# A change to a kernel

A Trainium2 kernel in raw Bass. Each change is traced through the code before it is run; then its result is given, and at the end why.

## The inputs

From the reference program:

~~~python
kernel_name = 'mk_prb_d1_jaxref_r2_e6e043'
_drawn_inputs = setup_inputs
def setup_inputs(seed: int=0):
    np.random.seed(seed)
    _w = jnp.asarray
    def _L0_attn_setup():
        import jax, jax.numpy as jnp
        import numpy as np
        BATCH, LENGTH = (2, 1024)
        D_INNER, D_STATE, DT_RANK = (512, 16, 64)
        DT_MIN, DT_MAX = (0.001, 0.1)
        key = jax.random.key(seed)
        k0, k1, k2, k3 = jax.random.split(key, 4)
        u = jax.random.normal(k0, (BATCH, LENGTH, D_INNER), dtype=jnp.float32)
        W_x = jax.random.normal(k1, (DT_RANK + 2 * D_STATE, D_INNER), dtype=jnp.float32) * 0.02
        W_dt = jax.random.normal(k2, (D_INNER, DT_RANK), dtype=jnp.float32) * DT_RANK ** (-0.5)
        dt = jnp.exp(jax.random.uniform(k3, (D_INNER,), dtype=jnp.float32) * (np.log(DT_MAX) - np.log(DT_MIN)) + np.log(DT_MIN))
        b_dt = dt + jnp.log(-jnp.expm1(-dt))
        log_A = jnp.log(jnp.tile(jnp.arange(1, D_STATE + 1, dtype=jnp.float32), (D_INNER, 1)))
        D_param = jnp.ones((D_INNER,), dtype=jnp.float32)
        return {'u': u, 'W_x': W_x, 'W_dt': W_dt, 'b_dt': b_dt, 'log_A': log_A, 'D_param': D_param}
    _L0_attn_in = _L0_attn_setup()
    def _L0_ffn_setup():
        import jax, jax.numpy as jnp
        import numpy as np
        FP8_E4M3_MAX = 448.0
        def fake_quant_fp8(t):
            amax = jnp.max(jnp.abs(t))
            scale = FP8_E4M3_MAX / jnp.maximum(amax, 1e-12)
            q = (t * scale).astype(jnp.float8_e4m3fn).astype(jnp.float32)
            return q / scale
        key = jax.random.key(seed)
        k1, k2, k3 = jax.random.split(key, 3)
        d_in, d_out = (512, 512)
        x = jax.random.normal(k1, (4, 4096, d_in), dtype=jnp.float32)
        weight = jax.random.normal(k2, (d_out, d_in), dtype=jnp.float32) * (1.0 / np.sqrt(d_in))
        bias = jax.random.normal(k3, (d_out,), dtype=jnp.float32) * 0.01
        return {'x': x, 'weight': weight, 'bias': bias}
    _L0_ffn_in = _L0_ffn_setup()
    _d = {'L0_attn_u': _L0_attn_in['u'], 'L0_attn_W_x': _L0_attn_in['W_x'], 'L0_attn_W_dt': _L0_attn_in['W_dt'], 'L0_attn_b_dt': _L0_attn_in['b_dt'], 'L0_attn_log_A': _L0_attn_in['log_A'], 'L0_attn_D_param': _L0_attn_in['D_param'], 'L0_ffn_weight': _L0_ffn_in['weight'], 'L0_ffn_bias': _L0_ffn_in['bias']}
    _x0 = _d['L0_attn_u']
    _d['L0_attn_u'] = jax.random.normal(jax.random.fold_in(jax.random.key(seed), 1), (32, 1024, 512), dtype=_x0.dtype)
    del _x0
    return _d
def setup_inputs(seed=0):
    import zlib
    import numpy as np
    out = dict(_drawn_inputs(seed))
    spreads = {'L0_attn_D_param': (1.0, 0.2)}
    factors = {'L0_attn_W_dt': 5.469, 'L0_attn_b_dt': 3.731, 'L0_attn_log_A': 4.382, 'L0_ffn_bias': 8.0}
    for name, (base, spread) in spreads.items():
        noise = np.random.default_rng([zlib.crc32(name.encode()), seed]).standard_normal(out[name].shape)
        drawn = base * np.exp(spread * noise) if base else spread * noise
        out[name] = jnp.asarray(drawn.astype(out[name].dtype))
    for name, factor in factors.items():
        out[name] = (out[name] * factor).astype(out[name].dtype)
    return out
~~~

## The kernel

This version passes the check below. Parts that the changes do not touch are left out, as marked.

~~~python
from contextlib import ExitStack
import concourse.bass as bass
from concourse import mybir
F32 = mybir.dt.float32
F32R = mybir.dt.float32r
BF16 = mybir.dt.bfloat16
U16 = mybir.dt.uint16
ALU = mybir.AluOpType
ACT = mybir.ActivationFunctionType
AX_X = mybir.AxisListType.X
P = 128
NC = 4
L = NC * P
D = 512
NS = 16
RANK = 64
BC0 = RANK
DIRECT = (3, 7, 11, 15)
TURNED = [n for n in range(NS) if n not in DIRECT]
NT = len(TURNED)
LAG = 3
NH = 4
EPS = 1e-5
FP8_MAX = 448.0
EXPONENT_HIGH = 0x7F80
ROUND = 1.5 * 2.0 ** 20
FP8_LEAST_NORMAL = 2.0 ** -6
NCREP = 4
DBL = [(4, 1), (4, 2), (4, 3), (4, 3)]
def misc_slots():
    slots = {(n, c): [] for n in range(NS) for c in range(NC)}
    def put(kind, name, places):
        for i, place in enumerate(places):
            slots[place].append((name if len(places) == 1 else f"{name}{i}", kind))
    for n in range(NS):
        put("p" if n == NS - 1 else "m", f"crep{(n + 1) % NS}", [(n, 0)])
        if n + 1 in DIRECT:
            put("m", f"brep{n + 1}", [(n, 1)])
    put("p", "xnT", [(3, 0), (3, 1), (3, 2), (3, 3)])
    put("p", "dbl", [DBL[0]])
    put("e", "yT", [(5, 1), (5, 2), (5, 3), (6, 0)])
    put("p", "pre", [(6, 1), (6, 2), (6, 3), (7, 0)])
    put("p", "BT", [(7, 1)])
    put("p", "duT", [(13, 1), (13, 2), (13, 3), (14, 0)])
    put("m", "ffn", [(14, 2), (14, 3), (15, 2), (15, 3)])
    return slots
SLOTS = misc_slots()
EARLY = ("crep", "brep")
ACT_LATE = 2
PROLOGUE = (["WxT", "WdtT", "wT0", "wT1", "wT2", "wT3", "amaxT", "amaxB"] + [f"xnT{i}" for i in range(NC)]
            + ["dbl", "BT"] + [f"pre{i}" for i in range(NC)] + [f"duT{i}" for i in range(NC)] + ["crep0"])
QUANTISE = [(0, 1), (0, 3), (1, 2)]
EPILOGUE = [f"yT{i}" for i in range(NC)]
def parts(name):
    what = name.rstrip("0123456789")
    return what, int(name[len(what):] or 0)
def ordered(kinds):
    return [name for n in range(NS) for c in range(NC) for name, kind in SLOTS[(n, c)] if kind in kinds]
BODY = {"first": ordered("mp"), "mid": ordered("emp"), "last": ordered("em")}
class MiscEvents:
    def __init__(self, chunks):
        self.chunks = chunks
        self.per = len(BODY["mid"])
        assert self.per % 2 == 0
        self.start = {"pro": 0, "first": len(PROLOGUE)}
        self.mid = len(PROLOGUE) + len(BODY["first"])
        self.start["mid"] = self.start["last"] = self.mid
        self.names = {"pro": PROLOGUE, "epi": EPILOGUE, **BODY}
        assert (self.per * (chunks - 2)) % 2 == 0
        self.start["epi"] = self.mid + len(BODY["last"])
    def at(self, kind, K, name):
        pos = self.start[kind] + self.names[kind].index(name)
        count = pos // 2 + 1
        if kind in ("mid", "last"):
            return pos % 2, (K - 1) * (self.per // 2) + count
        if kind == "epi":
            return pos % 2, (self.chunks - 2) * (self.per // 2) + count
        return pos % 2, count
def build(nc, u, W_x, W_dt, b_dt, log_A, D_param, weight, bias, out):
# ... lines 80 to 87 left out
    def chunk_of(dram, K):
        if isinstance(K, int):
            return dram[K]
        return dram[bass.ds(K, 1)].rearrange("o p i d -> p (o i) d")
    with ExitStack() as ctx:
        def sb(name, shape, dt=F32):
            return ctx.enter_context(nc.sbuf_tensor(name, shape, dt))
        def psum(name, shape, dt=F32):
            return ctx.enter_context(nc.psum_tensor(name, shape, dt))
        def sem(name):
            return ctx.enter_context(nc.semaphore(name))
        xt = sb("xt", [P, 2, NC, D])
        xnT = sb("xnT", [P, 2, NC, L])
        delta = sb("delta", [P, 2, NC, L])
        du = sb("du", [P, 2, NC, L])
        duT = sb("duT", [P, 2, NC, D])
        bchl = sb("bchl", [P, 2, L], F32R)
        BT = sb("BT", [P, 2, NC, NS])
        work = sb("work", [P, 4, NC, L])
        xn = expo = work[:, 0]
        scaled = logs = work[:, 1]
        yD = relu = work[:, 2]
        outt = onep = work[:, 3]
        xq = sb("xq", [P, NC, L], BF16)
        dbl = sb("dbl", [P, L])
        bT = sb("bT", [P, 2, NC, D])
        bdir = sb("bdir", [P, NC, L])
        avals = sb("avals", [P, NC, L])
        h = sb("h", [P, NH, NC, L])
        crep = sb("crep", [P, NCREP, L])
        state = sb("state", [P, NS, NC])
        one = sb("one", [P, NC])
# ... lines 120 to 125 left out
        Aneg = sb("Aneg", [P, NC, NS])
        bdt = sb("bdt", [P, NC])
        Dcol = sb("Dcol", [P, NC])
        bias_r = sb("bias_r", [2, D], F32R)
# ... lines 130 to 140 left out
        w_in = xt[:, 0]
        ones = duT[:, 1, 0, 0:P]
        pairs = duT[:, 1, 3, 0:32]
        bias2 = duT[0:2, 1, 1]
        bias_hi = duT[0:2, 1, 2]
# ... lines 146 to 148 left out
        Y = [psum(f"Y{c}", [P, L]) for c in range(NC)]
        BP = [psum(f"BP{j}", [P, L]) for j in range(2)]
        M = [psum(f"M{j}", [P, 512]) for j in range(2)]
# ... lines 152 to 174 left out
        relu_ready = sem("relu_ready")
        e_ready = sem("e_ready")
        logs_ready = sem("logs_ready")
        onep_ready = sem("onep_ready")
        sums_ready = sem("sums_ready")
        corr_ready = sem("corr_ready")
        delta_ready = sem("delta_ready")
        du_ready = sem("du_ready")
        duT_ready = sem("duT_ready")
        quant_steps = sem("quant_steps")
        shifted = sem("shifted")
        xq_ready = sem("xq_ready")
        bT_ready = sem("bT_ready")
        a_ready = sem("a_ready")
        b_ready = sem("b_ready")
        bdir_ready = sem("bdir_ready")
        scan_done = sem("scan_done")
# ... lines 192 to 198 left out
        stored = sem("stored")
        block = ctx.enter_context(nc.Block())
        def wait(eng, s, value):
            if isinstance(value, int) and value <= 0:
                return
            eng.wait_ge(s, value)
        def for_chunks(eng, body):
            body("first", 0, 0)
            with eng.Fori(0, (chunks - 2) // 2) as i:
                body("mid", i * 2 + 1, 1)
                body("mid", i * 2 + 2, 0)
            body("last", chunks - 1, 1)
        def events(kind, n, c):
            return [(name, k) for name, k in SLOTS[(n, c)] if name in BODY[kind]
                    and not (k == "e" and kind == "first") and not (k == "p" and kind == "last")]
        def turned_count(K, n):
            return K * (NT * NC) + NC * len([m for m in TURNED if m < n])
        @block.sync
        def _(sp):
            sp.dma_start(w_in, weight.rearrange("(j p) d -> p j d", p=P)).then_inc(consts_loaded, 16)
            sp.dma_start(Wx_in, W_x).then_inc(consts_loaded, 16)
            sp.dma_start(Wdt_in, W_dt.rearrange("(c p) r -> p c r", p=P)).then_inc(consts_loaded, 16)
            sp.dma_start(Aneg[:, :, :], log_A.rearrange("(c p) n -> p c n", p=P)).then_inc(consts_loaded, 16)
            with nc.allow_non_contiguous_dma(reason="two vectors of 512 numbers, a column for each block"):
                sp.dma_start(bdt[:, :], b_dt.rearrange("(c p) -> p c", p=P)).then_inc(consts_loaded, 16)
                sp.dma_start(Dcol[:, :], D_param.rearrange("(c p) -> p c", p=P)).then_inc(consts_loaded, 16)
            for r in range(2):
                sp.dma_start(duT[r:r + 1, 1, 1], bias.rearrange("(o d) -> o d", o=1)).then_inc(consts_loaded, 16)
            for j in range(4):
                sp.dma_start(work[:, j], chunk_of(x_dram, j)).then_inc(stat_x[j], 16)
            with sp.Fori(1, chunks // 4) as g:
                for j in range(4):
                    sp.wait_ge(stat_used, g * 4 + (j - 3))
                    sp.dma_start(work[:, j], chunk_of(x_dram, g * 4 + j)).then_inc(stat_x[j], 16)
            sp.wait_ge(weights_ready, 1)
            sp.dma_start(xt[:, 0], chunk_of(x_dram, 0)).then_inc(x_loaded[0], 16)
            def body(kind, K, q):
                if kind != "last":
                    wait(sp, x_used, K)
                    sp.dma_start(xt[:, 1 - q], chunk_of(x_dram, K + 1)).then_inc(x_loaded[1 - q], 16)
                if kind != "first":
                    sp.wait_ge(out_ready, K)
                    sp.dma_start(chunk_of(out_dram, K - 1), outt).then_inc(stored, 16)
            for_chunks(sp, body)
            sp.wait_ge(out_ready, chunks)
            sp.dma_start(chunk_of(out_dram, chunks - 1), outt).then_inc(stored, 16)
            sp.wait_ge(stored, 16 * chunks)
        @block.gpsimd
        def _(pool):
            g = nc.gpsimd
            g.memset(ident[:, :], 0.0)
            g.memset(pairs, 0.0)
            g.memset(one[:, :], 1.0)
            g.memset(ones, 1.0).then_inc(zeroed, 1)
            pool.wait_ge(zeroed, 1)
            g.affine_select(out=ident[:, :], in_=ident[:, :], compare_op=ALU.not_equal, fill=1.0, base=0,
                            pattern=[[-1, P]], channel_multiplier=1)
            g.affine_select(out=pairs, in_=pairs, compare_op=ALU.not_equal, fill=1.0, base=-BC0,
                            pattern=[[-1, 32]], channel_multiplier=1).then_inc(zeroed, 1)
            pool.wait_ge(zeroed, 2)
            g.affine_select(out=pairs, in_=pairs, compare_op=ALU.not_equal, fill=1.0, base=-BC0 - 32,
                            pattern=[[-1, 32]], channel_multiplier=1).then_inc(consts_ready, 1)
            def correct(Q):
                pool.wait_ge(onep_ready, Q + 1)
                pool.wait_ge(logs_ready, Q + 1)
                g.tensor_tensor(expo, expo, onep, ALU.subtract).then_inc(corr_ready, 1)
            def add_delta(Q, q):
                pool.wait_ge(sums_ready, Q + 1)
                pool.wait_ge(corr_ready, Q + 1)
                g.tensor_tensor(delta[:, q], relu, expo, ALU.add).then_inc(delta_ready, 1)
            def times_x(Q, q):
                pool.wait_ge(delta_ready, Q + 1)
                g.tensor_tensor(du[:, q], delta[:, q], xnT[:, q], ALU.mult).then_inc(du_ready, 1)
            def round_up(Q):
                pool.wait_ge(quant_steps, 3 * Q + 3)
                g.tensor_tensor(scaled, scaled, xq[:, :, :], ALU.add).then_inc(shifted, 1)
            def round_back(Q):
                pool.wait_ge(shifted, Q + 1)
                g.tensor_tensor(xq[:, :, :], scaled, xq[:, :, :], ALU.subtract).then_inc(xq_ready, 1)
            correct(0)
            add_delta(0, 0)
            times_x(0, 0)
            def body(kind, K, q):
                for n in range(NS):
                    step = K * NS + n
                    pool.wait_ge(scan_done, K * (NS * NC) + NC * (n + 1))
                    pool.wait_ge(crep_ready, step + 1)
                    hn = h[:, n % NH]
                    if q == 0:
                        g.tensor_tensor(state[:, n, :], hn[:, :, L - 1], one[:, :], ALU.mult).then_inc(state_saved, 1)
                        saved = K * (NS // 2) + n + 1
                        pool.wait_ge(state_saved, saved)
                    g.tensor_tensor(hn, hn, crep[:, n % NCREP].unsqueeze(1).to_broadcast([P, NC, L]),
                                    ALU.mult).then_inc(prod_done, 1)
                    if n == 1:
                        round_up(K)
                    if n == 3:
                        round_back(K)
                    if kind != "last":
                        if n == 8:
                            correct(K + 1)
                        if n == 10:
                            add_delta(K + 1, 1 - q)
                        if n == 11:
                            times_x(K + 1, 1 - q)
            for_chunks(pool, body)
        @block.scalar
        def _(act):
            a = nc.scalar
            def take(kind, K, name):
                bank, count = misc.at(kind, K, name)
                act.wait_ge(misc_ready[bank], count)
                return M[bank], misc_used[bank]
            def normalise(Q, q, i):
                if i == 0:
                    act.wait_ge(x_loaded[q], Q * 8 + (16 - 8 * q))
                t = Q * NC + i
                col = slice(t, t + 1) if isinstance(t, int) else bass.ds(t, 1)
                ins = a.activation(xn[:, i], xt[:, q, i], ACT.Identity, bias=nmr[:, col], scale=rstd[:, col])
                if i == NC - 1:
                    ins.then_inc(xn_ready, 1)
            def event(kind, K, name, Q, q):
                what, i = parts(name)
                if what not in ("crep", "xnT", "dbl", "BT", "pre", "duT"):
                    return
                bank, used = take(kind, K, name)
                if what == "crep":
                    wait(act, prod_done, Q * NS + i - NCREP + 1)
                    a.activation(crep[:, i % NCREP], bank[:, :], ACT.Copy).then_inc(crep_ready, 1)
                    act.wait_ge(crep_ready, Q * NS + i + 1)
                    act.sem_inc(used, 1)
                elif what == "xnT":
                    wait(act, y_taken, (Q - 2) * NC + i + 1)
                    a.activation(xnT[:, q, i], bank[:, :], ACT.Copy).then_inc(xnT_ready, 1)
                    act.wait_ge(xnT_ready, Q * NC + i + 1)
                    act.sem_inc(used, 1)
                elif what == "dbl":
                    a.activation(dbl[:, :], bank[:, :], ACT.Copy)
                    a.activation(bchl[BC0:P, q], bank[BC0:P, :], ACT.Copy).then_inc(dbl_ready, 1)
                    act.wait_ge(dbl_ready, Q + 1)
                    act.sem_inc(used, 1)
                elif what == "BT":
                    a.activation(BT[:, q], bank[:, :].rearrange("p (i m) -> p i m", i=NC)[:, :, BC0:BC0 + NS],
                                 ACT.Copy).then_inc(BT_ready, 1)
                    act.wait_ge(BT_ready, Q + 1)
                    act.sem_inc(used, 1)
                elif what == "pre":
                    a.activation(expo[:, i], bank[:, :], ACT.Abs, bias=bdt[:, i:i + 1])
                    a.activation(relu[:, i], bank[:, :], ACT.Relu, bias=bdt[:, i:i + 1]).then_inc(relu_ready, 1)
                    act.wait_ge(relu_ready, Q * NC + i + 1)
                    act.sem_inc(used, 1)
                elif what == "duT":
                    a.activation(duT[:, q, i], bank[:, :], ACT.Copy).then_inc(duT_ready, 1)
                    act.wait_ge(duT_ready, Q * NC + i + 1)
                    act.sem_inc(used, 1)
            def exponential(Q):
                act.wait_ge(relu_ready, NC * Q + NC)
                a.activation(expo, expo, ACT.Exp, scale=-1.0).then_inc(e_ready, 1)
            def logarithm(Q):
                act.wait_ge(e_ready, Q + 1)
                wait(act, xq_ready, Q)
                a.activation(logs, expo, ACT.Ln, bias=1.0).then_inc(logs_ready, 1)
            def make_bT(Q, q, n, i):
                if n in DIRECT:
                    return
                s = Q * NT + TURNED.index(n)
                if i == 0:
                    wait(act, b_ready, (s - 1) * NC)
                    if n == 0:
                        act.wait_ge(BT_ready, Q + 1)
                if n == 0:
                    act.wait_ge(duT_ready, NC * Q + i + 1)
                ins = a.activation(bT[:, TURNED.index(n) % 2, i], duT[:, q, i], ACT.Copy, scale=BT[:, q, i, n:n + 1])
                if i == NC - 1:
                    ins.then_inc(bT_ready, 1)
            act.wait_ge(consts_loaded, 16 * 8)
            a.activation(Aneg[:, :, :], Aneg[:, :, :], ACT.Exp).then_inc(A_exp, 1)
            act.wait_ge(std_asked, 1)
            a.activation(tmp2, tmp, ACT.Sqrt).then_inc(std_ready, 1)
            act.wait_ge(scales_ready, 1)
            for i in range(NC):
                normalise(0, 0, i)
            for name in PROLOGUE[8:]:
                event("pro", 0, name, 0, 0)
                if name == "pre3":
                    exponential(0)
                    logarithm(0)
            for i in range(NC):
                make_bT(0, 0, 0, i)
            def body(kind, K, q):
                for n in range(NS):
                    for c in range(NC):
                        unit = K * (NS * NC) + n * NC + c
                        if n == 0 and c == 0:
                            act.wait_ge(delta_ready, K + 1)
                        wait(act, scan_done, unit - NC + 1)
                        a.activation(avals[:, c], delta[:, q, c], ACT.Exp, scale=Aneg[:, c, n:n + 1]).then_inc(a_ready, 1)
                        if n + 1 < NS:
                            make_bT(K, q, n + 1, c)
                        elif kind != "last":
                            make_bT(K + 1, 1 - q, 0, c)
                        slot = n * NC + c
                        for name, k in events(kind, *divmod(slot - ACT_LATE, NC)) if slot >= ACT_LATE else []:
                            Q, r = (K, q) if k == "m" else (K + 1, 1 - q)
                            if k != "e":
                                event(kind, K, name, Q, r)
                        if kind != "last":
                            if 5 <= slot < 5 + NC:
                                normalise(K + 1, 1 - q, slot - 5)
                            if (n, c) == (7, 2):
                                exponential(K + 1)
                            if (n, c) == (8, 0):
                                logarithm(K + 1)
            for_chunks(act, body)
        @block.vector
        def _(dve):
            v = nc.vector
            steps = [0]
            def upper_half(t):
                return t.bitcast(U16).rearrange("p c (l two) -> p c l two", two=2)[:, :, :, 1]
            def link(ins):
                steps[0] += 1
                ins.then_inc(chain, 1)
                dve.wait_ge(chain, steps[0])
            def take(kind, K, name):
                bank, count = misc.at(kind, K, name)
                dve.wait_ge(misc_ready[bank], count)
                return M[bank], misc_used[bank]
            with dve.Fori(0, chunks // 4) as grp:
                for j in range(4):
                    dve.wait_ge(stat_x[j], grp * 16 + 16)
                    t = (grp * 4 + j) * NC
                    v.tensor_reduce(rowmax[:, bass.ds(t, NC)], work[:, j], AX_X, ALU.max)
                    v.tensor_reduce(rowmin[:, bass.ds(t, NC)], work[:, j], AX_X, ALU.min)
                    for i in range(NC):
                        last = v.bn_stats(stats[:, bass.ds(t + i, 1)].rearrange("p o s -> p (o s)"), work[:, j, i])
                    last.then_inc(stat_used, 1)
            dve.wait_ge(stat_used, chunks)
            half = D // 2
            link(v.tensor_tensor(mean, stats[:, :, 1], stats[:, :, 4], ALU.add))
            link(v.tensor_tensor(tmp, stats[:, :, 1], stats[:, :, 4], ALU.subtract))
            link(v.tensor_tensor(tmp, tmp, tmp, ALU.mult))
            link(v.tensor_tensor(var, stats[:, :, 2], stats[:, :, 5], ALU.add))
            link(v.tensor_scalar(var, var, 1.0 / D, None, ALU.mult))
            link(v.scalar_tensor_tensor(var, tmp, 0.25, var, ALU.mult, ALU.add))
            link(v.tensor_scalar(mean, mean, 0.5, None, ALU.mult))
            v.tensor_scalar(tmp, var, EPS, None, ALU.add).then_inc(std_asked, 1)
            dve.wait_ge(std_ready, 1)
            link(v.reciprocal(rstd[:, :], tmp2))
# ... lines 448 to 481 left out
            dve.sem_inc(used, 1)
            v.tensor_scalar(amax2[0:2, 6:8], ident[0:2, 0:2], amax2[0:2, 4:5], None, ALU.mult).then_inc(amax_row, 1)
            bank, used = take("pro", 0, "amaxB")
            link(v.tensor_scalar(scales[:, 0:2], bank[:, 0:2], 1e-12, None, ALU.max))
            dve.sem_inc(used, 1)
            link(v.reciprocal(scales[:, 2:4], scales[:, 0:2]))
            link(v.tensor_scalar(scales[:, 2:4], scales[:, 2:4], FP8_MAX, None, ALU.mult))
            link(v.tensor_tensor(scales[:, 4:5], scales[:, 2:3], scales[:, 3:4], ALU.mult))
            link(v.reciprocal(scales[:, 5:6], scales[:, 4:5]))
            link(v.tensor_scalar(bias2, bias2, scales[0:2, 4:5], None, ALU.mult))
            link(v.tensor_copy(bias_hi.bitcast(F32R), bias2))
            link(v.tensor_tensor(bias2, bias2, bias_hi, ALU.subtract))
            link(v.tensor_scalar(bias2, bias2, ident[0:2, 1:2], None, ALU.mult))
            link(v.scalar_tensor_tensor(bias_r[:, :], bias_hi, ident[0:2, 0:1], bias2,
                                        ALU.mult, ALU.add))
            link(v.tensor_scalar(wTf, wTf, scales[:, 3:4], None, ALU.mult))
            link(v.tensor_scalar(wq[:, :, :].bitcast(U16), upper_half(wTf), EXPONENT_HIGH, None, ALU.bitwise_and))
            link(v.tensor_scalar(wq[:, :, :], wq[:, :, :], FP8_LEAST_NORMAL, ROUND, ALU.max, ALU.mult))
            link(v.tensor_tensor(wTf, wTf, wq[:, :, :], ALU.add))
            link(v.tensor_tensor(wq[:, :, :], wTf, wq[:, :, :], ALU.subtract))
            dve.sem_inc(weights_ready, 1)
            dve.sem_inc(scales_ready, 1)
            def low_halves(Q, q):
                dve.wait_ge(dbl_ready, Q + 1)
                v.tensor_tensor(bchl[96:P, q], dbl[96:P, :], bchl[96:P, q].bitcast(F32),
                                ALU.subtract).then_inc(lows_ready, 1)
            def one_plus(Q):
                dve.wait_ge(e_ready, Q + 1)
                wait(dve, stored, 16 * (Q - 1))
                v.tensor_scalar(onep, expo, 1.0, -1.0, ALU.add, ALU.add).then_inc(onep_ready, 1)
            def add_logs(Q):
                dve.wait_ge(logs_ready, Q + 1)
                v.tensor_tensor(relu, relu, logs, ALU.add).then_inc(sums_ready, 1)
            def quantise(Q, q, step):
                if step == 0:
                    ins = v.tensor_scalar(scaled, xnT[:, q], scales[:, 2:3], None, ALU.mult)
                elif step == 1:
                    dve.wait_ge(quant_steps, 3 * Q + 1)
                    ins = v.tensor_scalar(xq[:, :, :].bitcast(U16), upper_half(scaled),
                                          EXPONENT_HIGH, None, ALU.bitwise_and)
                else:
                    dve.wait_ge(quant_steps, 3 * Q + 2)
                    ins = v.tensor_scalar(xq[:, :, :], xq[:, :, :], FP8_LEAST_NORMAL, ROUND, ALU.max, ALU.mult)
                ins.then_inc(quant_steps, 1)
            def add_D(Q, q, c):
                dve.wait_ge(sum_done, (Q * NS + NS - 1) * NC + c + 1)
                v.scalar_tensor_tensor(yD[:, c], xnT[:, q, c], Dcol[:, c:c + 1], Y[c][:, :],
                                       ALU.mult, ALU.add).then_inc(y_taken, 1)
            def event(kind, K, name, Q, q):
                what, i = parts(name)
                if what == "brep":
                    bank, used = take(kind, K, name)
                    j = Q * len(DIRECT) + DIRECT.index(i) + 1
                    v.tensor_tensor(bdir[:, :, :], du[:, q], bank[:, :].unsqueeze(1).to_broadcast([P, NC, L]),
                                    ALU.mult).then_inc(bdir_ready, 1)
                    dve.wait_ge(bdir_ready, j)
                    dve.sem_inc(used, 1)
                elif what == "ffn":
                    if i == 0:
                        wait(dve, stored, 16 * Q)
                    bank, used = take(kind, K, name)
                    v.scalar_tensor_tensor(outt[:, i], bank[:, :], scales[:, 5:6], xt[:, q, i],
                                           ALU.mult, ALU.add).then_inc(part_ready, 1)
                    dve.wait_ge(part_ready, Q * NC + i + 1)
                    dve.sem_inc(used, 1)
                    if i == NC - 1:
                        dve.sem_inc(x_used, 1)
                elif what == "yT":
                    bank, used = take(kind, K, name)
                    ins = v.tensor_tensor(outt[:, i], outt[:, i], bank[:, :], ALU.add)
                    ins.then_inc(used, 1)
                    if i == NC - 1:
                        dve.wait_ge(used, misc.at(kind, K, name)[1])
                        dve.sem_inc(out_ready, 1)
            low_halves(0, 0)
            one_plus(0)
            add_logs(0)
            def body(kind, K, q):
                for n in range(NS):
                    for c in range(NC):
                        unit = K * (NS * NC) + n * NC + c
                        if n == LAG - 1 and kind != "first":
                            add_D(K - 1, 1 - q, c)
                        wait(dve, sum_done, unit - NH * NC + 1)
                        dve.wait_ge(a_ready, unit + 1)
                        if n in DIRECT:
                            if c == 0:
                                dve.wait_ge(bdir_ready, K * len(DIRECT) + DIRECT.index(n) + 1)
                            b = bdir[:, c]
                        else:
                            done = turned_count(K, n) + c + 1
                            dve.wait_ge(b_ready, done)
                            b = BP[c % 2][:, :]
                        initial = 0.0 if q == 0 else state[:, n, c:c + 1]
                        v.tensor_tensor_scan(h[:, n % NH, c], avals[:, c], b, initial,
                                             ALU.mult, ALU.add).then_inc(scan_done, 1)
                        for name, k in events(kind, n, c):
                            Q, r = (K, q) if k == "m" else (K - 1, 1 - q)
                            if k != "p":
                                event(kind, K, name, Q, r)
                        if (n, c) in QUANTISE:
                            quantise(K, q, QUANTISE.index((n, c)))
                        if kind != "last":
                            if (n, c) == (5, 3):
                                low_halves(K + 1, 1 - q)
                            if (n, c) == (8, 0):
                                one_plus(K + 1)
                            if (n, c) == (8, 2):
                                add_logs(K + 1)
            for_chunks(dve, body)
            for c in range(NC):
                add_D(chunks - 1, 1, c)
            for name in EPILOGUE:
                event("epi", 0, name, chunks - 1, 1)
        @block.tensor
        def _(pe):
            t = nc.tensor
            def free(kind, K, name):
                bank, count = misc.at(kind, K, name)
                wait(pe, misc_used[bank], count - 1)
                return M[bank], misc_ready[bank]
            def event(kind, K, name, Q, q):
                what, i = parts(name)
                if what == "dbl" and kind != "pro":
                    return
                bank, ready = free(kind, K, name)
                if what in ("crep", "brep"):
                    if what == "crep" and i == 0:
                        pe.wait_ge(lows_ready, Q + 1)
                    col = i + (NS if what == "crep" else 0)
                    last = t.matmul(bank[:, :], pairs_r[BC0:P, col:col + 1].to_broadcast([P - BC0, P]),
                                    bchl[BC0:P, q], start=True, stop=True)
                elif what == "xnT":
                    pe.wait_ge(xn_ready, Q + 1)
                    for j in range(NC):
                        last = t.transpose(bank[:, j * P:(j + 1) * P], xn[:, j, i * P:(i + 1) * P], ident[:, :])
                elif what == "dbl":
                    pe.wait_ge(xnT_ready, NC * Q + NC)
                    for c in range(NC):
                        last = t.matmul(bank[:, :], WxT[:, c], xnT[:, q, c], start=(c == 0), stop=(c == NC - 1))
                elif what == "BT":
                    pe.wait_ge(dbl_ready, Q + 1)
                    for j in range(NC):
                        last = t.transpose(bank[:, j * P:(j + 1) * P], dbl[:, j * P:(j + 1) * P], ident[:, :])
                elif what == "pre":
                    last = t.matmul(bank[:, :], WdtT[:, i * P:(i + 1) * P], dbl[0:RANK, :], start=True, stop=True)
                elif what == "duT":
                    pe.wait_ge(du_ready, Q + 1)
                    for c in range(NC):
                        last = t.transpose(bank[:, c * P:(c + 1) * P], du[:, q, c, i * P:(i + 1) * P], ident[:, :])
                elif what == "ffn":
                    pe.wait_ge(xq_ready, Q + 1)
                    for c in range(NC):
                        t.matmul(bank[:, :], xq[:, c, i * P:(i + 1) * P], wq[:, c], start=(c == 0), stop=False)
                    last = t.matmul(bank[:, :], one_r[:, 0:1].to_broadcast([2, P]), bias_r[:, :], start=False, stop=True)
                elif what == "yT":
                    pe.wait_ge(y_taken, NC * Q + NC)
                    for c in range(NC):
                        last = t.transpose(bank[:, c * P:(c + 1) * P], yD[:, c, i * P:(i + 1) * P], ident[:, :])
                last.then_inc(ready, 1)
            def projection(kind, K, Q, q, c):
                bank, ready = free(kind, K, "dbl")
                if c == 0:
                    pe.wait_ge(xnT_ready, NC * Q + NC)
                ins = t.matmul(bank[:, :], WxT[:, c], xnT[:, q, c], start=(c == 0), stop=(c == NC - 1))
                if c == NC - 1:
                    ins.then_inc(ready, 1)
            pe.wait_ge(consts_ready, 1)
            pe.wait_ge(consts_loaded, 16 * 8)
            bank, ready = free("pro", 0, "WxT")
            for c in range(NC):
# ... lines 653 to 663 left out
            bank, ready = free("pro", 0, "amaxT")
            pe.wait_ge(amax_ready, 1)
            t.transpose(bank[0:2, 0:P], amax2[:, 0:2], ident[:, :]).then_inc(ready, 1)
            bank, ready = free("pro", 0, "amaxB")
            pe.wait_ge(amax_row, 1)
            t.matmul(bank[:, 0:2], ones[0:2, :], amax2[0:2, 6:8], start=True, stop=True).then_inc(ready, 1)
            for name in PROLOGUE[8:]:
                event("pro", 0, name, 0, 0)
            def add_up(K, n, c):
                step = K * NS + n
                if c == 0:
                    pe.wait_ge(prod_done, step + 1)
                if n == 0:
                    wait(pe, y_taken, (K - 1) * NC + c + 1)
                t.matmul(Y[c][:, :], ident[:, :], h[:, n % NH, c], start=(n == 0),
                         stop=(n == NS - 1)).then_inc(sum_done, 1)
            def body(kind, K, q):
                for n in range(NS):
                    for c in range(NC):
                        now = [(name, *{"m": (K, q), "e": (K - 1, 1 - q), "p": (K + 1, 1 - q)}[k])
                               for name, k in events(kind, n, c)]
                        for name, Q, r in now:
                            if parts(name)[0] in EARLY:
                                event(kind, K, name, Q, r)
                        if n not in DIRECT:
                            s = TURNED.index(n)
                            if c == 0:
                                pe.wait_ge(bT_ready, K * NT + s + 1)
                            if c >= 2:
                                before = K * (NS * NC) + n * NC + c - 2
                            elif s:
                                before = K * (NS * NC) + TURNED[s - 1] * NC + c + 2
                            else:
                                before = (K - 1) * (NS * NC) + TURNED[-1] * NC + c + 2
                            wait(pe, scan_done, before + 1)
                            for j in range(NC):
                                last = t.transpose(BP[c % 2][:, j * P:(j + 1) * P],
                                                   bT[:, s % 2, j, c * P:(c + 1) * P], ident[:, :])
                            last.then_inc(b_ready, 1)
                        if n >= LAG:
                            add_up(K, n - LAG, c)
                        elif kind != "first":
                            add_up(K - 1, n - LAG + NS, c)
                        for name, Q, r in now:
                            if parts(name)[0] not in EARLY:
                                event(kind, K, name, Q, r)
                        if kind != "last":
                            for block in range(NC):
                                if DBL[block] == (n, c):
                                    projection(kind, K, K + 1, 1 - q, block)
# ... lines 714 to 719 left out
_INS = ["L0_attn_u", "L0_attn_W_x", "L0_attn_W_dt", "L0_attn_b_dt", "L0_attn_log_A", "L0_attn_D_param",
        "L0_ffn_weight", "L0_ffn_bias"]
def kernel(**inputs):
# ... lines 723 to 728 left out
    for name in _INS:
        a = _np.ascontiguousarray(inputs[name])
        arrays[f"in_{name}"] = a
        args.append(nc.dram_tensor(f"in_{name}", a.shape, _mybir.dt.from_np(a.dtype), kind="ExternalInput").ap())
    shape = inputs["L0_attn_u"].shape
    out = nc.dram_tensor("out_0", shape, _mybir.dt.float32, kind="ExternalOutput").ap()
# ... lines 735 to 738 left out
~~~

## The check

Each version is built for the chip and then run in the instruction-level simulator with its race detector on. The run must end, and the outputs must be finite and agree with the reference within bounds. A version can fail by a data race, a semaphore race, a deadlock, NaN or inf, wrong values, a read of memory that it has not written, or a refusal by the build. The simulator fills memory that was never written with NaN and refuses most reads of bytes that still belong to an earlier tile.

## Change 1, to the kernel above

~~~diff
--- before.py
+++ after.py
@@ -15,7 +15,7 @@
 NS = 16
 RANK = 64
 BC0 = RANK
-DIRECT = (3, 7, 11, 15)
+DIRECT = (4, 7, 9, 15)
 TURNED = [n for n in range(NS) if n not in DIRECT]
 NT = len(TURNED)
 LAG = 3
@@ -38,11 +38,11 @@
             put("m", f"brep{n + 1}", [(n, 1)])
     put("p", "xnT", [(3, 0), (3, 1), (3, 2), (3, 3)])
     put("p", "dbl", [DBL[0]])
-    put("e", "yT", [(5, 1), (5, 2), (5, 3), (6, 0)])
-    put("p", "pre", [(6, 1), (6, 2), (6, 3), (7, 0)])
-    put("p", "BT", [(7, 1)])
-    put("p", "duT", [(13, 1), (13, 2), (13, 3), (14, 0)])
-    put("m", "ffn", [(14, 2), (14, 3), (15, 2), (15, 3)])
+    put("e", "yT", [(6, 1), (6, 3), (7, 1), (7, 2)])
+    put("p", "pre", [(5, 1), (5, 2), (5, 3), (6, 0)])
+    put("p", "BT", [(9, 1)])
+    put("p", "duT", [(14, 0), (14, 1), (14, 2), (14, 3)])
+    put("m", "ffn", [(13, 1), (13, 3), (15, 1), (15, 3)])
     return slots
 SLOTS = misc_slots()
 EARLY = ("crep", "brep")
@@ -105,9 +105,9 @@
         BT = sb("BT", [P, 2, NC, NS])
         work = sb("work", [P, 4, NC, L])
         xn = expo = work[:, 0]
-        scaled = logs = work[:, 1]
-        yD = relu = work[:, 2]
-        outt = onep = work[:, 3]
+        scaled = onep = work[:, 1]
+        yD = work[:, 2]
+        outt = work[:, 3]
         xq = sb("xq", [P, NC, L], BF16)
         dbl = sb("dbl", [P, L])
         bT = sb("bT", [P, 2, NC, D])
@@ -258,26 +258,34 @@
             pool.wait_ge(zeroed, 2)
             g.affine_select(out=pairs, in_=pairs, compare_op=ALU.not_equal, fill=1.0, base=-BC0 - 32,
                             pattern=[[-1, 32]], channel_multiplier=1).then_inc(consts_ready, 1)
-            def correct(Q):
+            halves_of = [slice(0, NC // 2), slice(NC // 2, NC)]
+            def correct(Q, q, half):
+                cs = halves_of[half]
                 pool.wait_ge(onep_ready, Q + 1)
-                pool.wait_ge(logs_ready, Q + 1)
-                g.tensor_tensor(expo, expo, onep, ALU.subtract).then_inc(corr_ready, 1)
-            def add_delta(Q, q):
+                g.tensor_tensor(onep[:, cs], expo[:, cs], onep[:, cs], ALU.subtract).then_inc(corr_ready, 1)
+            def add_delta(Q, q, half):
+                cs = halves_of[half]
                 pool.wait_ge(sums_ready, Q + 1)
-                pool.wait_ge(corr_ready, Q + 1)
-                g.tensor_tensor(delta[:, q], relu, expo, ALU.add).then_inc(delta_ready, 1)
-            def times_x(Q, q):
-                pool.wait_ge(delta_ready, Q + 1)
-                g.tensor_tensor(du[:, q], delta[:, q], xnT[:, q], ALU.mult).then_inc(du_ready, 1)
-            def round_up(Q):
+                pool.wait_ge(corr_ready, 2 * Q + half + 1)
+                g.tensor_tensor(delta[:, q, cs], du[:, q, cs], onep[:, cs], ALU.add).then_inc(delta_ready, 1)
+            def times_x(Q, q, half):
+                cs = halves_of[half]
+                pool.wait_ge(delta_ready, 2 * Q + half + 1)
+                g.tensor_tensor(du[:, q, cs], delta[:, q, cs], xnT[:, q, cs], ALU.mult).then_inc(du_ready, 1)
+            def round_up(Q, q, half):
+                cs = halves_of[half]
                 pool.wait_ge(quant_steps, 3 * Q + 3)
-                g.tensor_tensor(scaled, scaled, xq[:, :, :], ALU.add).then_inc(shifted, 1)
-            def round_back(Q):
-                pool.wait_ge(shifted, Q + 1)
-                g.tensor_tensor(xq[:, :, :], scaled, xq[:, :, :], ALU.subtract).then_inc(xq_ready, 1)
-            correct(0)
-            add_delta(0, 0)
-            times_x(0, 0)
+                g.tensor_tensor(scaled[:, cs], scaled[:, cs], xq[:, cs], ALU.add).then_inc(shifted, 1)
+            def round_back(Q, q, half):
+                cs = halves_of[half]
+                pool.wait_ge(shifted, 2 * Q + half + 1)
+                g.tensor_tensor(xq[:, cs], scaled[:, cs], xq[:, cs], ALU.subtract).then_inc(xq_ready, 1)
+            preparation = {7: [(correct, 0)], 8: [(correct, 1)], 9: [(add_delta, 0)], 10: [(add_delta, 1)],
+                           11: [(times_x, 0)], 12: [(times_x, 1)]}
+            quantisation = {1: [(round_up, 0)], 2: [(round_up, 1)], 3: [(round_back, 0)], 4: [(round_back, 1)]}
+            for stage in (correct, add_delta, times_x):
+                for half in range(2):
+                    stage(0, 0, half)
             def body(kind, K, q):
                 for n in range(NS):
                     step = K * NS + n
@@ -290,17 +298,11 @@
                         pool.wait_ge(state_saved, saved)
                     g.tensor_tensor(hn, hn, crep[:, n % NCREP].unsqueeze(1).to_broadcast([P, NC, L]),
                                     ALU.mult).then_inc(prod_done, 1)
-                    if n == 1:
-                        round_up(K)
-                    if n == 3:
-                        round_back(K)
+                    for stage, half in quantisation.get(n, []):
+                        stage(K, q, half)
                     if kind != "last":
-                        if n == 8:
-                            correct(K + 1)
-                        if n == 10:
-                            add_delta(K + 1, 1 - q)
-                        if n == 11:
-                            times_x(K + 1, 1 - q)
+                        for stage, half in preparation.get(n, []):
+                            stage(K + 1, 1 - q, half)
             for_chunks(pool, body)
         @block.scalar
         def _(act):
@@ -344,20 +346,17 @@
                     act.sem_inc(used, 1)
                 elif what == "pre":
                     a.activation(expo[:, i], bank[:, :], ACT.Abs, bias=bdt[:, i:i + 1])
-                    a.activation(relu[:, i], bank[:, :], ACT.Relu, bias=bdt[:, i:i + 1]).then_inc(relu_ready, 1)
+                    a.activation(du[:, q, i], bank[:, :], ACT.Relu, bias=bdt[:, i:i + 1]).then_inc(relu_ready, 1)
                     act.wait_ge(relu_ready, Q * NC + i + 1)
                     act.sem_inc(used, 1)
+                    a.activation(expo[:, i], expo[:, i], ACT.Exp, scale=-1.0).then_inc(e_ready, 1)
                 elif what == "duT":
                     a.activation(duT[:, q, i], bank[:, :], ACT.Copy).then_inc(duT_ready, 1)
                     act.wait_ge(duT_ready, Q * NC + i + 1)
                     act.sem_inc(used, 1)
-            def exponential(Q):
-                act.wait_ge(relu_ready, NC * Q + NC)
-                a.activation(expo, expo, ACT.Exp, scale=-1.0).then_inc(e_ready, 1)
-            def logarithm(Q):
-                act.wait_ge(e_ready, Q + 1)
-                wait(act, xq_ready, Q)
-                a.activation(logs, expo, ACT.Ln, bias=1.0).then_inc(logs_ready, 1)
+            def logarithm(Q, q):
+                act.wait_ge(e_ready, NC * Q + NC)
+                a.activation(delta[:, q], expo, ACT.Ln, bias=1.0).then_inc(logs_ready, 1)
             def make_bT(Q, q, n, i):
                 if n in DIRECT:
                     return
@@ -381,8 +380,7 @@
             for name in PROLOGUE[8:]:
                 event("pro", 0, name, 0, 0)
                 if name == "pre3":
-                    exponential(0)
-                    logarithm(0)
+                    logarithm(0, 0)
             for i in range(NC):
                 make_bT(0, 0, 0, i)
             def body(kind, K, q):
@@ -390,7 +388,7 @@
                     for c in range(NC):
                         unit = K * (NS * NC) + n * NC + c
                         if n == 0 and c == 0:
-                            act.wait_ge(delta_ready, K + 1)
+                            act.wait_ge(delta_ready, 2 * K + 2)
                         wait(act, scan_done, unit - NC + 1)
                         a.activation(avals[:, c], delta[:, q, c], ACT.Exp, scale=Aneg[:, c, n:n + 1]).then_inc(a_ready, 1)
                         if n + 1 < NS:
@@ -403,12 +401,10 @@
                             if k != "e":
                                 event(kind, K, name, Q, r)
                         if kind != "last":
-                            if 5 <= slot < 5 + NC:
-                                normalise(K + 1, 1 - q, slot - 5)
-                            if (n, c) == (7, 2):
-                                exponential(K + 1)
+                            if 6 <= slot < 6 + NC:
+                                normalise(K + 1, 1 - q, slot - 6)
                             if (n, c) == (8, 0):
-                                logarithm(K + 1)
+                                logarithm(K + 1, 1 - q)
             for_chunks(act, body)
         @block.vector
         def _(dve):
@@ -506,14 +502,15 @@
                 v.tensor_tensor(bchl[96:P, q], dbl[96:P, :], bchl[96:P, q].bitcast(F32),
                                 ALU.subtract).then_inc(lows_ready, 1)
             def one_plus(Q):
-                dve.wait_ge(e_ready, Q + 1)
-                wait(dve, stored, 16 * (Q - 1))
+                dve.wait_ge(e_ready, NC * Q + NC)
+                wait(dve, xq_ready, 2 * Q)
                 v.tensor_scalar(onep, expo, 1.0, -1.0, ALU.add, ALU.add).then_inc(onep_ready, 1)
-            def add_logs(Q):
+            def add_logs(Q, q):
                 dve.wait_ge(logs_ready, Q + 1)
-                v.tensor_tensor(relu, relu, logs, ALU.add).then_inc(sums_ready, 1)
+                v.tensor_tensor(du[:, q], du[:, q], delta[:, q], ALU.add).then_inc(sums_ready, 1)
             def quantise(Q, q, step):
                 if step == 0:
+                    dve.wait_ge(delta_ready, 2 * Q + 2)
                     ins = v.tensor_scalar(scaled, xnT[:, q], scales[:, 2:3], None, ALU.mult)
                 elif step == 1:
                     dve.wait_ge(quant_steps, 3 * Q + 1)
@@ -532,6 +529,8 @@
                 if what == "brep":
                     bank, used = take(kind, K, name)
                     j = Q * len(DIRECT) + DIRECT.index(i) + 1
+                    before = Q * NS + i - min((i - m) % NS or NS for m in DIRECT)
+                    wait(dve, scan_done, (before + 1) * NC)
                     v.tensor_tensor(bdir[:, :, :], du[:, q], bank[:, :].unsqueeze(1).to_broadcast([P, NC, L]),
                                     ALU.mult).then_inc(bdir_ready, 1)
                     dve.wait_ge(bdir_ready, j)
@@ -555,7 +554,7 @@
                         dve.sem_inc(out_ready, 1)
             low_halves(0, 0)
             one_plus(0)
-            add_logs(0)
+            add_logs(0, 0)
             def body(kind, K, q):
                 for n in range(NS):
                     for c in range(NC):
@@ -584,10 +583,10 @@
                         if kind != "last":
                             if (n, c) == (5, 3):
                                 low_halves(K + 1, 1 - q)
-                            if (n, c) == (8, 0):
+                            if (n, c) == (7, 0):
                                 one_plus(K + 1)
-                            if (n, c) == (8, 2):
-                                add_logs(K + 1)
+                            if (n, c) == (8, 3):
+                                add_logs(K + 1, 1 - q)
             for_chunks(dve, body)
             for c in range(NC):
                 add_D(chunks - 1, 1, c)
@@ -626,11 +625,11 @@
                 elif what == "pre":
                     last = t.matmul(bank[:, :], WdtT[:, i * P:(i + 1) * P], dbl[0:RANK, :], start=True, stop=True)
                 elif what == "duT":
-                    pe.wait_ge(du_ready, Q + 1)
+                    pe.wait_ge(du_ready, 2 * Q + 2)
                     for c in range(NC):
                         last = t.transpose(bank[:, c * P:(c + 1) * P], du[:, q, c, i * P:(i + 1) * P], ident[:, :])
                 elif what == "ffn":
-                    pe.wait_ge(xq_ready, Q + 1)
+                    pe.wait_ge(xq_ready, 2 * Q + 2)
                     for c in range(NC):
                         t.matmul(bank[:, :], xq[:, c, i * P:(i + 1) * P], wq[:, c], start=(c == 0), stop=False)
                     last = t.matmul(bank[:, :], one_r[:, 0:1].to_broadcast([2, P]), bias_r[:, :], start=False, stop=True)
~~~

### Trace

1. The hunks, in order.
- `DIRECT` becomes (4, 7, 9, 15): `TURNED`, the brep slots, `bdir`, `bT`, `BP`.
- `misc_slots`: yT, pre, BT, duT and ffn move; PSUM banks `M` and `misc_ready`/`misc_used` counts follow.
- Aliases: `onep` moves to `work[:, 1]` beside `scaled`; `yD` and `outt` stand alone; `logs` and `relu` go.
- Pool: five stages split into halves of c; counts on `corr_ready`, `delta_ready`, `du_ready`, `shifted`, `xq_ready` double; `correct` writes `onep`.
- Scalar: Relu goes to `du`, Exp runs per block (`e_ready` four per chunk), Ln goes to `delta`; normalise moves one slot.
- Vector: new waits in `one_plus`, `quantise`, brep; new places for `one_plus` and `add_logs`.
- Tensor: duT and ffn wait for doubled counts.

2. `TURNED` = 0,1,2,3,5,6,8,10,11,12,13,14, so `NT` stays 12. brep lands at (3,1), (6,1), (8,1), (14,1), none inside a direct n. Is single-buffered `bdir` overwritten early? The new wait gives distances 5, 3, 2, 6 for i = 4, 7, 9, 15: for brep9 it waits for scan_done through n=7, for brep4 of chunk 0 the value is 0 and is skipped. All those scans precede it on the same queue, so it also cannot block.

3. `bT` slots: for n=5, s=4 and `wait(act, b_ready, (s - 1) * NC)` covers s=0..2, so slot 0's s=2 was consumed. For n=10, s=7 covers n=6 at s=5. For the next chunk's n=0, it covers n=13. `BP` reuse waits on `TURNED[s - 1]`, which follows the new list.

4. Bank parity: per chunk 16+4+4+1+4+4+1+4+4 = 42, even; the first body has 38, the last 32. In one slot crep or brep is put first and also issued first by `EARLY`, so (6,0), (6,1), (14,0), (14,1) agree with `ordered`. No event falls between `dbl` at (4,1) and its last projection at (4,3).

5. Does pre0 at (5,1) read `dbl` before ScalarE writes it? The order is dbl, crep6, pre0, so pre0 has dbl's bank and `free` waits for dbl's `used`, which follows `act.wait_ge(dbl_ready, Q + 1)`. pre1 to pre3 follow on the same tensor queue. In the prologue BT waits for `dbl_ready` first. BT at (9,1) still reads the same `dbl`, whose next write comes after the next chunk's projection.

6. Banks around n=5..8 in a mid chunk: pre0 a, pre1 b, pre2 a, crep7 b, pre3 a, brep7 b, yT0 a, yT1 b, crep8 a, yT2 b, yT3 a, crep9 b, brep9 a. Can the tensor queue stop for ever? brep7 at (6,1) waits for crep7's copy at ScalarE slot 26, which needs scans through unit 22 (5,2) and product 3; both need only earlier tensor work. pre2 needs slot 23, hence scan (4,3), fed by brep4 at (3,1). yT1 needs VectorE's brep7 at (6,1). crep8 needs yT0 there. yT3 at (7,2) needs crep8 copied at slot 30, scan (6,2) and product 4. Each points backwards.

7. Tail: crep14 x, ffn0 y, ffn1 x, crep15 y, duT0 x, brep15 y, duT1 x, duT2 y, duT3 x, crep0 y, ffn2 x, ffn3 y. brep15 at (14,1) waits for ScalarE slot 58, which needs scan (13,2) and product 11. duT2 needs VectorE's brep15 at (14,1); crep0 needs slot 60, scan (14,0); ffn3 needs crep0 at slot 62, scan (14,2), product 12. duT0 waits for `du_ready` from Pool at n=12, which needs scan (12,3). No cycle. The last body drops the p events and gives crep15 y, brep15 x, ffn2 y, ffn3 x, all backward.

8. Does `make_bT(K + 1, 1 - q, 0, c)` run before its later duT copy on its own queue? It sits at slots 60..63 before events; duT0..3 are copied at 58, 59, 60, 61. i=2 at slot 62 finds duT2 copied at 60, and i=3 at 63 finds duT3 at 61. It does not block.

9. `du` as Relu target: chunk K writes `du[:, 1 - q]` from slot 23. Old readers are chunk K-1's breps and earlier duT transposes; the ScalarE wait for scan (4,3) of K follows the breps. `add_logs` waits for `logs_ready`, raised after ScalarE itself waited for `relu_ready`. `times_x` overwrites a half only after its `delta_ready` count, when that half of `add_delta` has read it.

10. `delta[:, 1 - q]` as Ln target at (8,0): chunk K-1's exponentials precede it on ScalarE, and its `scan_done` wait at (8,0) proves them complete, since each scan waited for its `a_ready`. Pool's old read in `times_x` is ordered by `du_ready`, duT and ScalarE's `take`. `add_delta` overwrites Ln only after `sums_ready`.

11. `expo`: Abs and Relu issue, then `act.wait_ge(relu_ready, Q * NC + i + 1)`, then Exp in place; the FIFO makes Abs earlier than Relu. `one_plus` and Ln wait for `e_ready` 4Q+4. `correct` no longer writes `expo`, so the removed `logs_ready` wait guards nothing. Could normalise of the next chunk, from slot 6, overwrite `expo` while Pool reads it? `act.wait_ge(delta_ready, 2 * K + 2)` at (0,0) requires both `add_delta` halves, each after its `correct`.

12. `onep` shares `work[:, 1]` with `scaled`. Writing it at (7,0) waits for `xq_ready` 2(K+1), both `round_back` halves, done by Pool at n=3 and 4, needing scan (4,3): no block. In the other direction `quantise` step 0 has `dve.wait_ge(delta_ready, 2 * Q + 2)`, so both onep halves were read. For Q=0 the zero wait is skipped; nothing was quantised.

13. Halves: `corr_ready` 2Q+half+1 is raised at n=7 and 8 and waited for at 9 and 10; `shifted` likewise at 1, 2 and 3, 4. Only Pool raises these. Same partitions are used throughout, and each result is waited for, as the Trainium skill's GPSIMD page demands only across cores. All operands are in SBUF, legal for Pool.

14. `outt` and `yD`: the removed `stored` wait protected `onep` in `outt`, which is gone; ffn0 at (13,1) still waits for `stored` 16Q, raised after yT3 at (7,2). yT reads `yD` after `y_taken`; the next `add_D` follows VectorE's consumption of yT3. xnT at (3,0) finds normalise finished at slot 9.

15. Values: relu + ln(1+e) + (e - ((e+1) - 1)), then times x, as before. Space does not grow.

16. Left out in part: lines 130-148, which may alias setup buffers. The printed prologue waits put that setup before normalise.

17. No fault was found. The riskiest new access is `one_plus` writing `work[:, 1]` in place of `scaled`, closed by `wait(dve, xq_ready, 2 * Q)` and, going back, by the `delta_ready` wait in `quantise`. The forecast is a pass, with residual doubt over the unprinted aliases.

Verdict before the run: it passes the check (chance of passing: 87 in 100).

### Result

The version passed the check.

## Why change 1 passed

A near version failed with a data race:

~~~text
RaceCondition: Single-core race (core 0)
WRITE(bdir) without proper synchronization with prior op READ(bdir) which is DVE instruction #474, but this WRITE is only synchronized with DVE instructions through #473.
Prior Instruction I-3162 : DVE TensorScalarPtr wait:S[a_ready]>=31 out=[dt.float32@h_set+7168:[[8192, 128], [1, 512]]] in=[dt.float32@avals_set+1024:[[2048, 128], [1, 512]], 0, dt.float32@bdir_set+1024:[[2048, 128], [1, 512]]] op0=AluOpType.mult reverse0=False op1=AluOpType.add reverse1=False apply_transpose=False is_tensor_scalar_addr=False is_scalar_tensor_tensor=True is_tensor_tensor_scan=True negate_second_output=False  update:S[scan_done]++1
[cut]
~~~

From that version to this one (the hunks that bear on the fault; 14 others are left out):

~~~diff
--- before.py
+++ after.py
@@ -528,4 +530,6 @@
                     bank, used = take(kind, K, name)
                     j = Q * len(DIRECT) + DIRECT.index(i) + 1
+                    before = Q * NS + i - min((i - m) % NS or NS for m in DIRECT)
+                    wait(dve, scan_done, (before + 1) * NC)
                     v.tensor_tensor(bdir[:, :, :], du[:, q], bank[:, :].unsqueeze(1).to_broadcast([P, NC, L]),
                                     ALU.mult).then_inc(bdir_ready, 1)
~~~

`bdir` has one buffer, and `DIRECT = (4, 7, 9, 15)` puts 7 and 9 only two apart. `brep9`, at (8,1), overwrites `bdir` soon after the n=7 scans read it. The line that keeps this right is `wait(dve, scan_done, (before + 1) * NC)`. In chunk 0, `before` is 9 - 2 = 7, so it waits for 32 and covers units 28 to 31.

The near version lacks that wait. Its prior read carries `S[a_ready]>=31`, unit 30, which is (7,2); `h_set+7168` (slot 3, c=2) agrees. The message does not name the writer; likely it is `brep9`. Just before, the scan of unit 33 waited for `a_ready` 34. ScalarE raised that after `wait(act, scan_done, unit - NC + 1)`, 30, which proves scans through unit 29, (7,1). That matches "only synchronized with DVE instructions through #473", with (7,2) as #474.

The first kernel, with direct steps four apart, was covered by that chain: `brep7` at (6,1) had proof through unit 21, beyond n=3's last unit, 15.

The rule, from the message, is that a same-engine overwrite on VectorE needs a proven completion. Harm on a chip from the near version was not run.

The trace in hindsight. Step 2 decided it: it asked whether `bdir` is overwritten early and closed that with the new wait; its distances 5, 3, 2, 6 recount correctly.

Step 4 is false in "the last 32": the last body has 27 names (15 crep, 4 brep, 4 ffn, 4 yT), since 15 of the 42 are p events. The even 42 that the parity rests on is right, so the conclusion stands.

Step 17 names `one_plus` over `scaled` as riskiest; the near run instead shows the `bdir` overwrite failing.

Step 16 rested on left-out lines, and step 17 kept a doubt over aliases there. The pass settles that doubt for the simulator, and the deadlock questions of steps 6 and 7 too.

To carry over. When a change to step positions shortens the distance between two uses of a single buffer, recompute which reads the existing semaphore chain proves finished before the overwrite, even when reader and writer share a queue.
